# A change to a kernel

A Trainium2 kernel in raw Bass. Each change is traced through the code before it is run; then its result is given, and at the end why.

## The reference

~~~python
import numpy as np
import jax
import jax.numpy as jnp
def _softmax(x, axis=-1):
    return jax.nn.softmax(x, axis=axis)
def _gelu(x):
    return jax.nn.gelu(x, approximate=True)
def _silu(x):
    return jax.nn.silu(x)
def _sigmoid(x):
    return jax.nn.sigmoid(x)
def _layernorm(x, axis=-1, eps=1e-05):
    m = jnp.mean(x, axis=axis, keepdims=True)
    v = jnp.var(x, axis=axis, keepdims=True)
    return (x - m) / jnp.sqrt(v + eps)
def _scatter_add(tgt, idx, src, axis=0):
    return tgt.at[idx].add(src)
def _segment_sum(src, seg, n):
    return jax.ops.segment_sum(src, seg, n)
kernel_name = 'mk_rec_standalone_d1_rec_r8_596371'
def setup_inputs(seed: int=0):
    np.random.seed(seed)
    _w = jnp.asarray
    def _rec_inputs():
        import jax
        import jax.numpy as jnp
        _rk = jax.random.key(seed)
        r_state = -0.000928989 + 1.00043 * jax.random.normal(jax.random.fold_in(_rk, 1), (2048, 256), jnp.float32)
        r_token = jax.random.randint(jax.random.fold_in(_rk, 2), (2048,), 49, 31986, jnp.int32)
        return (r_state, r_token)
    r_state, r_token = _rec_inputs()
    def _L0_rec_setup():
        import jax, jax.numpy as jnp
        import numpy as np
        VOCAB = 4000
        HIDDEN = 256
        NLAYERS = 6
        BATCH = 512
        key = jax.random.key(seed)
        k1, k2, k3, k4 = jax.random.split(key, 4)
        state = jax.random.normal(k1, (BATCH, HIDDEN), dtype=jnp.float32)
        token = jax.random.randint(k2, (BATCH,), 0, VOCAB, dtype=jnp.int32)
        ih = jax.random.normal(k3, (NLAYERS, VOCAB, HIDDEN), dtype=jnp.float32) * 0.02
        hh = jax.random.normal(k4, (NLAYERS, HIDDEN, HIDDEN), dtype=jnp.float32) * 0.02
        return {'state': state, 'token': token, 'ih': ih, 'hh': hh}
    _L0_rec_all = _L0_rec_setup()
    _L0_rec_in = {k: v for k, v in _L0_rec_all.items() if k in ('ih', 'hh')}
    del _L0_rec_all
    return {'r_state': r_state, 'r_token': r_token, 'L0_rec_ih': _L0_rec_in['ih'], 'L0_rec_hh': _L0_rec_in['hh']}
def reference(r_state, r_token, L0_rec_ih, L0_rec_hh):
    import jax
    import jax.numpy as jnp
    def _L0_rec_ref(state, token, ih, hh):
        import jax, jax.numpy as jnp
        import numpy as np
        VOCAB = 4000
        HIDDEN = 256
        NLAYERS = 6
        BATCH = 512
        n_layers = ih.shape[0]
        for i in range(n_layers):
            gate = ih[i][token]
            state = jnp.tanh(state + jnp.matmul(state, hh[i]) * gate)
        return state
    y = _L0_rec_ref(r_state, r_token, L0_rec_ih, L0_rec_hh)
    return y
_drawn_inputs = setup_inputs
def setup_inputs(seed=0):
    import zlib
    import numpy as np
    out = dict(_drawn_inputs(seed))
    spreads = {}
    factors = {'L0_rec_ih': 3.854, 'L0_rec_hh': 3.835}
    for name, (base, spread) in spreads.items():
        noise = np.random.default_rng([zlib.crc32(name.encode()), seed]).standard_normal(out[name].shape)
        drawn = base * np.exp(spread * noise) if base else spread * noise
        out[name] = jnp.asarray(drawn.astype(out[name].dtype))
    for name, factor in factors.items():
        out[name] = (out[name] * factor).astype(out[name].dtype)
    return out
~~~

## The kernel

This version passes the check below.

~~~python
import concourse.bass as bass
from concourse import mybir
from contextlib import ExitStack
def gated_recurrence(nc, token, state_cols, state_rows, weights, gate_rows, out):
    fp32, fp16 = mybir.dt.float32, mybir.dt.float16
    i32, u32 = mybir.dt.int32, mybir.dt.uint32
    ALU = mybir.AluOpType
    ACT = mybir.ActivationFunctionType
    P = 128
    ROWS = token.shape[0]
    LAYERS, _, KC, HID = weights.shape
    VOCAB = gate_rows.shape[0] - (P - 1)
    TILES = ROWS // P
    PAIR = 2
    PAIRS = TILES // PAIR
    LAST = LAYERS - 1
    SPLIT = LAYERS - 1
    order = [(l, q) for l in range(LAYERS) for q in range(PAIRS)]
    at = {lq: i for i, lq in enumerate(order)}
    STEPS = len(order)
    END = STEPS - 1
    DMA_PAIRS = (1, 3, 5, 7)
    LAST_TURN = (LAST - 1, PAIRS - 1)
    TURN_LAG = 3
    HEAD_LAG, HEAD_ROWS_LAG = 3, 1
    REST_LAG, REST_ROWS_LAG = 4, 2
    LAST_ON_DVE = (3, 5, 6, 7)
    WHOLE = 3
    ACT_FILLS = {-1: (4, 6, 9, 11), 0: (13,), 1: (15,)}
    DVE_FILLS = {-1: (3, 5, 7, 8, 10, 12), 0: (14,)}
    GROUPS = ((0, 1), (1, SPLIT))
    SUMS_AT = {0: 0, 2: 1, 3: 2, 4: 3, 5: 4}
    TOTALS_AT = {3: 0, 8: 1}
    HEADS_AT = {3: 0, 9: 1, 17: 2, 25: 3, 33: 4}
    RESTS_AT = {4: 0, 10: 1, 18: 2, 26: 3, 34: 4}
    WARM = 9
    TOP = 14
    STATE_SCALE = float(2 ** 15)
    MANTISSA, BIAS = 23, 127
    INDEX_STEPS, SCALE_STEPS = 3, 4
    LOAD_LAG = 3
    PRODUCTS, TURNED, COPIES = 3, 2, 2
    def by_dma(i):
        return order[i][0] < LAST and order[i][1] in DMA_PAIRS and order[i] != LAST_TURN
    def by_pe(i):
        return order[i][0] < LAST and not by_dma(i)
    def on_pool(i):
        layer, q = order[i]
        return layer > 0 and not (layer == LAST and q in LAST_ON_DVE)
    def pe_turns(i):
        return sum(by_pe(n) for n in range(i + 1))
    def dma_turns(i):
        return sum(by_dma(n) for n in range(i + 1))
    def pool_adds(i):
        return sum(on_pool(n) for n in range(i + 1))
    def vector_adds(i):
        return i + 1 - pool_adds(i)
    def landed(l, q):
        return 16 * (l + 1)
    def cuts(i):
        return [slice(j, j + 1) for j in range(PAIR)] if i == END else [slice(0, PAIR)]
    with ExitStack() as ctx:
        def sb(name, shape, dt):
            return ctx.enter_context(nc.sbuf_tensor(name, shape, dt))
        def ps(name, shape, dt):
            return ctx.enter_context(nc.psum_tensor(name, shape, dt))
        def sem(name):
            return ctx.enter_context(nc.semaphore(name))
        state = sb("state", [P, TILES, HID], fp32)
        first_cols = sb("first_cols", [P, PAIRS, KC, PAIR * P], fp32)
        split_cols = sb("split_cols", [P, PAIRS, 2, PAIR, KC, P], fp16)
        split_rows = sb("split_rows", [P, PAIRS, 2, PAIR, HID], fp16)
        gates = sb("gates", [P, TILES, LAYERS, HID], fp32)
        last_row = sb("last_row", [P, LAYERS * HID], fp32)
        sums = sb("sums", [P, PAIRS, PAIR, HID], fp32)
        w_full = sb("w_full", [P, LAYERS, KC * HID], fp32)
        w_head = sb("w_head", [P, SPLIT, KC * HID], fp16)
        w_rest = sb("w_rest", [P, SPLIT, KC * HID], fp16)
        w_abs = sb("w_abs", [P, KC * HID], fp32)
        w_sum = sb("w_sum", [P, SPLIT], fp32)
        w_total = sb("w_total", [P, SPLIT], fp32)
        w_expo = sb("w_expo", [P, SPLIT], i32)
        w_up = sb("w_up", [P, SPLIT], i32)
        w_down = sb("w_down", [P, SPLIT], i32)
        ones = sb("ones", [P, P], fp32)
        ident = sb("ident", [P, P], fp32)
        tok = sb("tok", [P, TILES], i32)
        wrap = sb("wrap", [P, TILES], fp32)
        tok_wrapped = sb("tok_wrapped", [P, TILES], fp32)
        index = sb("index", [P, TILES], u32)
        limit = sb("limit", [P, 1], i32)
        limit_f = sb("limit_f", [P, 1], fp32)
        products = [ps(f"products{n}", [P, PAIR, HID], fp32) for n in range(PRODUCTS)]
        turned = [ps(f"turned{n}", [P, PAIR, KC, P], fp32) for n in range(TURNED)]
        copies = [ps(f"copies{n}", [P, PAIR, HID], fp32) for n in range(COPIES)]
        spare = ps("spare", [P, PAIR, HID], fp32)
        tok_in = sem("tok_in")
        last_in = sem("last_in")
        w_in = [sem(f"w_in{l}") for l in range(LAYERS)]
        cols_in = [sem(f"cols_in{q}") for q in range(PAIRS)]
        rows_in = [sem(f"rows_in{q}") for q in range(PAIRS)]
        gates_in = [sem(f"gates_in{q}") for q in range(PAIRS)]
        act_filled = sem("act_filled")
        vector_filled = sem("vector_filled")
        ident_zero = sem("ident_zero")
        ident_ready = sem("ident_ready")
        limit_ready = sem("limit_ready")
        ones_ready = sem("ones_ready")
        index_steps = sem("index_steps")
        scale_steps = sem("scale_steps")
        w_sum_ready = sem("w_sum_ready")
        total_ready = sem("total_ready")
        w_head_ready = sem("w_head_ready")
        w_rest_ready = sem("w_rest_ready")
        product_ready = sem("product_ready")
        gated_ready = sem("gated_ready")
        vector_added = sem("vector_added")
        pool_added = sem("pool_added")
        state_ready = sem("state_ready")
        turned_ready = sem("turned_ready")
        turned_in = [sem(f"turned_in{q}") for q in range(PAIRS)]
        copy_ready = sem("copy_ready")
        head_ready = sem("head_ready")
        rest_ready = sem("rest_ready")
        head_rows_ready = sem("head_rows_ready")
        rest_rows_ready = sem("rest_rows_ready")
        stored = sem("stored")
        def pair_rows(t, q):
            return t[:, PAIR * q:PAIR * (q + 1), :]
        def product_bank(i, cut):
            return spare if cut.stop - cut.start < PAIR and cut.start > 0 else products[i % PRODUCTS]
        def turned_bank(i):
            return turned[(pe_turns(i) - 1) % TURNED]
        def copy_bank(i):
            return copies[(dma_turns(i) - 1) % COPIES]
        block = ctx.enter_context(nc.Block())
        @block.sync
        def _(sp):
            def load_cols(q):
                sp.dma_start(first_cols[:, q].rearrange("p c r -> p (c r)"),
                             state_cols[q].rearrange("k c r -> k (c r)")).then_inc(cols_in[q], 16)
            def load_rows(q):
                sp.dma_start(pair_rows(state, q), pair_rows(state_rows, q)).then_inc(rows_in[q], 16)
            def load_weights(l):
                sp.dma_start(w_full[:, l], weights[l].rearrange("p c n -> p (c n)")).then_inc(w_in[l], 16)
            sp.dma_start(tok[:, :], token.rearrange("(p t) -> p t", t=TILES)).then_inc(tok_in, 16)
            sp.dma_start(last_row[:, :], gate_rows[VOCAB - 1:]).then_inc(last_in, 16)
            load_cols(0)
            load_weights(0)
            load_cols(1)
            load_rows(0)
            load_cols(2)
            for i in range(STEPS):
                if i + 3 < PAIRS:
                    sp.wait_ge(product_ready, i + 1)
                    load_cols(i + 3)
                    load_rows(i + 1)
                    load_weights(i + 1)
                elif i + 3 == PAIRS:
                    load_rows(i + 1)
                    load_rows(i + 2)
                if i >= LOAD_LAG and by_dma(i - LOAD_LAG):
                    q = order[i - LOAD_LAG][1]
                    sp.wait_ge(rest_rows_ready, dma_turns(i - LOAD_LAG))
                    sp.dma_start_transpose(split_cols[:, q].rearrange("p s j k r -> p (s j k) r"),
                                           split_rows[:, q].rearrange("p s j n -> p (s j n)")).then_inc(turned_in[q], 16)
            out_v = out.rearrange("(p t) h -> p t h", t=TILES)
            stores = 0
            for i in range(STEPS):
                layer, q = order[i]
                if layer == LAST:
                    for n, cut in enumerate(cuts(i)):
                        stores += 1
                        sp.wait_ge(state_ready, i + 1 + n)
                        sp.dma_start(pair_rows(out_v, q)[:, cut], pair_rows(state, q)[:, cut]).then_inc(stored, 16)
            sp.wait_ge(stored, 16 * stores)
        @block.gpsimd
        def _(pool):
            nc.gpsimd.iota(limit[:, :], pattern=[[0, 1]], base=VOCAB - 1, channel_multiplier=1).then_inc(limit_ready, 1)
            nc.gpsimd.memset(ident[:, :], 0.0).then_inc(ident_zero, 1)
            pool.wait_ge(ident_zero, 1)
            nc.gpsimd.affine_select(out=ident[:, :], in_=ident[:, :], compare_op=ALU.not_equal, fill=1.0,
                                    base=0, pattern=[[-1, P]], channel_multiplier=1).then_inc(ident_ready, 1)
            pool.wait_ge(index_steps, INDEX_STEPS)
            by_act = [t for tiles in ACT_FILLS.values() for t in tiles]
            by_vector = [t for tiles in DVE_FILLS.values() for t in tiles]
            for t in range(TILES):
                offset = bass.IndirectOffsetOnAxis(ap=index[:, t:t + 1], axis=0)
                row = gates[:, t].rearrange("p l h -> p (l h)")
                if t < WHOLE:
                    pool.indirect_dma_start(row, None, gate_rows, offset).then_inc(gates_in[t // PAIR], 16)
                    continue
                if t in by_act:
                    pool.wait_ge(act_filled, by_act.index(t) + 1)
                else:
                    pool.wait_ge(vector_filled, by_vector.index(t) + 1)
                pool.indirect_dma_start(row, None, gate_rows, offset, bounds_check=VOCAB - 1,
                                        oob_is_err=False).then_inc(gates_in[t // PAIR], 16)
            for i in range(STEPS):
                if on_pool(i):
                    q = order[i][1]
                    pool.wait_ge(gated_ready, i + 1)
                    nc.gpsimd.tensor_tensor(sums[:, q], sums[:, q], pair_rows(state, q),
                                            ALU.add).then_inc(pool_added, 1)
        @block.tensor
        def _(pe):
            def first_product(q, j, bank):
                for k in range(KC):
                    last = nc.tensor.matmul(bank[:, j, :], first_cols[:, q, k, j * P:(j + 1) * P],
                                            w_full[:, 0, k * HID:(k + 1) * HID],
                                            start=(k == 0), stop=(k == KC - 1))
                return last
            def split_product(l, q, j, bank):
                terms = [(s, w, k) for k in range(KC) for s, w in ((0, w_head), (0, w_rest), (1, w_head))]
                for n, (s, w, k) in enumerate(terms):
                    last = nc.tensor.matmul(bank[:, j, :], split_cols[:, q, s, j, k, :],
                                            w[:, l - 1, k * HID:(k + 1) * HID],
                                            start=(n == 0), stop=(n == len(terms) - 1))
                return last
            def product(i):
                layer, q = order[i]
                if layer == 0:
                    pe.wait_ge(cols_in[q], 16)
                    if i == 0:
                        pe.wait_ge(w_in[0], 16)
                elif by_dma(at[layer - 1, q]):
                    pe.wait_ge(turned_in[q], landed(layer - 1, q))
                else:
                    pe.wait_ge(rest_ready, pe_turns(at[layer - 1, q]))
                if layer > 0 and q == 0:
                    pe.wait_ge(w_rest_ready, layer)
                if i >= PRODUCTS:
                    pe.wait_ge(gated_ready, i + 1 - PRODUCTS)
                for cut in cuts(i):
                    bank = product_bank(i, cut)
                    for j in range(cut.start, cut.stop):
                        last = first_product(q, j, bank) if layer == 0 else split_product(layer, q, j, bank)
                    last.then_inc(product_ready, 1)
            def turn(i):
                q = order[i][1]
                pe.wait_ge(state_ready, i + 1)
                if pe_turns(i) > TURNED:
                    pe.wait_ge(rest_ready, pe_turns(i) - TURNED)
                for j in range(PAIR):
                    for k in range(KC):
                        last = nc.tensor.transpose(turned_bank(i)[:, j, k, :],
                                                   state[:, PAIR * q + j, k * P:(k + 1) * P], ident[:, :])
                last.then_inc(turned_ready, 1)
            def totals(group):
                lo, hi = GROUPS[group]
                pe.wait_ge(w_sum_ready, hi)
                nc.tensor.matmul(spare[:, 0, lo:hi], ones[:, :], w_sum[:, lo:hi],
                                 start=True, stop=True).then_inc(total_ready, 1)
            pe.wait_ge(ones_ready, 1)
            for _ in range(WARM):
                nc.tensor.matmul(spare[:, 0, 0:P], ones[:, :], ones[:, :], start=True, stop=True)
            pe.wait_ge(ident_ready, 1)
            for i in range(STEPS):
                product(i)
                if i in TOTALS_AT:
                    totals(TOTALS_AT[i])
                if i >= TURN_LAG and by_pe(i - TURN_LAG):
                    turn(i - TURN_LAG)
        @block.scalar
        def _(act):
            def fill(t):
                act.wait_ge(last_in, 16)
                nc.scalar.activation(gates[:, t].rearrange("p l h -> p (l h)"), last_row[:, :],
                                     ACT.Copy).then_inc(act_filled, 1)
            def w_sums(l):
                act.wait_ge(w_in[1 + l], 16)
                if l >= 1:
                    act.wait_ge(w_sum_ready, l)
                nc.scalar.activation(w_abs[:, :], w_full[:, 1 + l, :], ACT.Abs,
                                     accum_out=w_sum[:, l:l + 1]).then_inc(w_sum_ready, 1)
            def w_make_head(l):
                act.wait_ge(scale_steps, (1 if l == 0 else 2) * SCALE_STEPS)
                nc.scalar.activation(w_head[:, l, :], w_full[:, 1 + l, :], ACT.Copy,
                                     scale=w_up[:, :].bitcast(fp32)[:, l:l + 1]).then_inc(w_head_ready, 1)
            def make_head(i):
                q = order[i][1]
                act.wait_ge(turned_ready, pe_turns(i))
                nc.scalar.activation(split_cols[:, q, 0], turned_bank(i)[:, :, :, :], ACT.Copy,
                                     scale=STATE_SCALE).then_inc(head_ready, 1)
            def make_head_rows(i):
                q = order[i][1]
                act.wait_ge(copy_ready, dma_turns(i))
                nc.scalar.activation(split_rows[:, q, 0], copy_bank(i)[:, :, :], ACT.Copy,
                                     scale=STATE_SCALE).then_inc(head_rows_ready, 1)
            def new_state(i):
                q = order[i][1]
                if on_pool(i):
                    act.wait_ge(pool_added, pool_adds(i))
                else:
                    act.wait_ge(vector_added, vector_adds(i))
                for n, cut in enumerate(cuts(i)):
                    if n >= 1:
                        act.wait_ge(vector_added, vector_adds(i) + n)
                    nc.scalar.activation(pair_rows(state, q)[:, cut], sums[:, q, cut], ACT.Tanh).then_inc(state_ready, 1)
                if by_dma(i):
                    if dma_turns(i) > COPIES:
                        act.wait_ge(rest_rows_ready, dma_turns(i) - COPIES)
                    nc.scalar.activation(copy_bank(i)[:, :, :], sums[:, q], ACT.Tanh).then_inc(copy_ready, 1)
            for t in ACT_FILLS[-1]:
                fill(t)
            for i in range(STEPS):
                if i >= HEAD_LAG and by_pe(i - HEAD_LAG):
                    make_head(i - HEAD_LAG)
                if i >= HEAD_ROWS_LAG and by_dma(i - HEAD_ROWS_LAG):
                    make_head_rows(i - HEAD_ROWS_LAG)
                new_state(i)
                for t in ACT_FILLS.get(i, ()):
                    fill(t)
                if i in SUMS_AT:
                    w_sums(SUMS_AT[i])
                if i in HEADS_AT:
                    w_make_head(HEADS_AT[i])
        @block.vector
        def _(dve):
            def fill(t):
                dve.wait_ge(last_in, 16)
                nc.vector.tensor_copy(gates[:, t].rearrange("p l h -> p (l h)"),
                                      last_row[:, :]).then_inc(vector_filled, 1)
            def scales(group):
                lo, hi = GROUPS[group]
                done = group * SCALE_STEPS
                dve.wait_ge(total_ready, group + 1)
                nc.vector.tensor_scalar(w_total[:, lo:hi], spare[:, 0, lo:hi], 2.0 ** -90, None,
                                        ALU.max).then_inc(scale_steps, 1)
                dve.wait_ge(scale_steps, done + 1)
                nc.vector.tensor_scalar(w_expo[:, lo:hi], w_total[:, lo:hi].bitcast(i32), 0x7F800000, None,
                                        ALU.bitwise_and).then_inc(scale_steps, 1)
                dve.wait_ge(scale_steps, done + 2)
                nc.vector.tensor_scalar(w_up[:, lo:hi], w_expo[:, lo:hi], -1.0,
                                        float((2 * BIAS + TOP) << MANTISSA),
                                        ALU.mult, ALU.add).then_inc(scale_steps, 1)
                nc.vector.tensor_scalar(w_down[:, lo:hi], w_expo[:, lo:hi], -float((TOP + 15) << MANTISSA), None,
                                        ALU.add).then_inc(scale_steps, 1)
            def w_make_rest(l):
                dve.wait_ge(w_head_ready, l + 1)
                nc.vector.scalar_tensor_tensor(out=w_rest[:, l, :], in0=w_full[:, 1 + l, :],
                                               scalar=w_up[:, :].bitcast(fp32)[:, l:l + 1], in1=w_head[:, l, :],
                                               op0=ALU.mult, op1=ALU.subtract).then_inc(w_rest_ready, 1)
            def gated(i, n, cut):
                layer, q = order[i]
                dve.wait_ge(product_ready, i + 1 + n)
                if layer == 0:
                    dve.wait_ge(gates_in[q], 16 * PAIR)
                product = product_bank(i, cut)[:, cut]
                g = pair_rows(gates, q)[:, cut, layer, :]
                if layer == 0:
                    nc.vector.tensor_tensor(sums[:, q, cut], product, g, ALU.mult).then_inc(gated_ready, 1)
                else:
                    down = w_down[:, :].bitcast(fp32)[:, layer - 1:layer]
                    nc.vector.scalar_tensor_tensor(out=sums[:, q, cut], in0=product, scalar=down, in1=g,
                                                   op0=ALU.mult, op1=ALU.mult).then_inc(gated_ready, 1)
            def add_state(i, n, cut):
                layer, q = order[i]
                dve.wait_ge(gated_ready, i + 1 + n)
                if layer == 0:
                    dve.wait_ge(rows_in[q], 16)
                nc.vector.tensor_tensor(sums[:, q, cut], sums[:, q, cut], pair_rows(state, q)[:, cut],
                                        ALU.add).then_inc(vector_added, 1)
            def make_rest(i):
                q = order[i][1]
                dve.wait_ge(head_ready, pe_turns(i))
                nc.vector.scalar_tensor_tensor(out=split_cols[:, q, 1], in0=turned_bank(i)[:, :, :, :],
                                               scalar=STATE_SCALE, in1=split_cols[:, q, 0], op0=ALU.mult,
                                               op1=ALU.subtract).then_inc(rest_ready, 1)
            def make_rest_rows(i):
                q = order[i][1]
                dve.wait_ge(head_rows_ready, dma_turns(i))
                nc.vector.scalar_tensor_tensor(out=split_rows[:, q, 1], in0=copy_bank(i)[:, :, :], scalar=STATE_SCALE,
                                               in1=split_rows[:, q, 0], op0=ALU.mult,
                                               op1=ALU.subtract).then_inc(rest_rows_ready, 1)
            nc.vector.memset(ones[:, :], 1.0).then_inc(ones_ready, 1)
            dve.wait_ge(limit_ready, 1)
            nc.vector.tensor_copy(limit_f[:, :], limit[:, :]).then_inc(limit_ready, 1)
            dve.wait_ge(tok_in, 16)
            nc.vector.tensor_scalar(wrap[:, :], tok[:, :], 0.0, float(VOCAB), ALU.is_lt,
                                    ALU.mult).then_inc(index_steps, 1)
            dve.wait_ge(index_steps, 1)
            nc.vector.tensor_tensor(tok_wrapped[:, :], tok[:, :], wrap[:, :], ALU.add).then_inc(index_steps, 1)
            dve.wait_ge(index_steps, 2)
            dve.wait_ge(limit_ready, 2)
            nc.vector.tensor_scalar(index[:, :], tok_wrapped[:, :], 0.0, limit_f[:, 0:1], ALU.max,
                                    ALU.min).then_inc(index_steps, 1)
            for t in DVE_FILLS[-1]:
                fill(t)
            for i in range(STEPS):
                for n, cut in enumerate(cuts(i)):
                    gated(i, n, cut)
                    if n == 0 and i >= REST_LAG and by_pe(i - REST_LAG):
                        make_rest(i - REST_LAG)
                    if n == 0 and i >= REST_ROWS_LAG and by_dma(i - REST_ROWS_LAG):
                        make_rest_rows(i - REST_ROWS_LAG)
                    if not on_pool(i):
                        add_state(i, n, cut)
                for t in DVE_FILLS.get(i, ()):
                    fill(t)
                if i in TOTALS_AT:
                    scales(TOTALS_AT[i])
                if i in RESTS_AT:
                    w_make_rest(RESTS_AT[i])
def kernel(**inputs):
    import numpy as _np
    import concourse.bacc as _bacc
    from concourse import mybir as _mybir
    from concourse.bass_utils import run_bass_kernel_spmd as _run
    state = _np.asarray(inputs["r_state"])
    token = _np.asarray(inputs["r_token"])
    ih = _np.asarray(inputs["L0_rec_ih"])
    hh = _np.asarray(inputs["L0_rec_hh"])
    rows, hid = state.shape
    layers, vocab, _ = ih.shape
    tiles, chunks = rows // 128, hid // 128
    gate_rows = ih.transpose(1, 0, 2).reshape(vocab, layers * hid)
    gate_rows = _np.concatenate([gate_rows, _np.repeat(gate_rows[-1:], 127, axis=0)])
    host = {
        "token": token,
        "state_cols": state.reshape(128, tiles // 2, 2, chunks, 128).transpose(1, 4, 3, 2, 0).reshape(
            tiles // 2, 128, chunks, 256),
        "state_rows": state.reshape(128, tiles, hid),
        "weights": hh.reshape(layers, chunks, 128, hid).transpose(0, 2, 1, 3),
        "gate_rows": gate_rows,
    }
    nc = _bacc.Bacc("TRN2", target_bir_lowering=False, num_devices=1)
    arrays, args = {}, []
    for name, a in host.items():
        a = _np.ascontiguousarray(a)
        arrays[f"in_{name}"] = a
        args.append(nc.dram_tensor(f"in_{name}", a.shape, _mybir.dt.from_np(a.dtype), kind="ExternalInput").ap())
    args.append(nc.dram_tensor("out_0", (rows, hid), _mybir.dt.float32, kind="ExternalOutput").ap())
    gated_recurrence(nc, *args)
    r = _run(nc, [arrays], core_ids=[0])
    return r.results[0]["out_0"]
~~~

## The check

Each version is built for the chip and then run in the instruction-level simulator with its race detector on. The run must end, and the outputs must be finite and agree with the reference within bounds. A version can fail by a data race, a semaphore race, a deadlock, NaN or inf, wrong values, a read of memory that it has not written, or a refusal by the build. The simulator fills memory that was never written with NaN and refuses most reads of bytes that still belong to an earlier tile.

## Change 1, to the kernel above

~~~diff
--- before.py
+++ after.py
@@ -25,9 +25,9 @@
     HEAD_LAG, HEAD_ROWS_LAG = 3, 1
     REST_LAG, REST_ROWS_LAG = 4, 2
     LAST_ON_DVE = (3, 5, 6, 7)
-    WHOLE = 3
-    ACT_FILLS = {-1: (4, 6, 9, 11), 0: (13,), 1: (15,)}
-    DVE_FILLS = {-1: (3, 5, 7, 8, 10, 12), 0: (14,)}
+    WHOLE = 2
+    ACT_FILLS = {-1: (2, 4, 6, 8), 0: (10, 12), 1: (14,)}
+    DVE_FILLS = {-1: (3, 5, 7), 0: (9, 11), 1: (13, 15)}
     GROUPS = ((0, 1), (1, SPLIT))
     SUMS_AT = {0: 0, 2: 1, 3: 2, 4: 3, 5: 4}
     TOTALS_AT = {3: 0, 8: 1}
@@ -71,8 +71,9 @@
         split_cols = sb("split_cols", [P, PAIRS, 2, PAIR, KC, P], fp16)
         split_rows = sb("split_rows", [P, PAIRS, 2, PAIR, HID], fp16)
         gates = sb("gates", [P, TILES, LAYERS, HID], fp32)
-        last_row = sb("last_row", [P, LAYERS * HID], fp32)
+        last_rows = sb("last_rows", [P, LAYERS * HID], fp32)
         sums = sb("sums", [P, PAIRS, PAIR, HID], fp32)
+        last_row = sums[0:1, PAIRS - LAYERS // PAIR:].rearrange("p q j h -> p (q j h)")
         w_full = sb("w_full", [P, LAYERS, KC * HID], fp32)
         w_head = sb("w_head", [P, SPLIT, KC * HID], fp16)
         w_rest = sb("w_rest", [P, SPLIT, KC * HID], fp16)
@@ -91,11 +92,16 @@
         limit = sb("limit", [P, 1], i32)
         limit_f = sb("limit_f", [P, 1], fp32)
         products = [ps(f"products{n}", [P, PAIR, HID], fp32) for n in range(PRODUCTS)]
-        turned = [ps(f"turned{n}", [P, PAIR, KC, P], fp32) for n in range(TURNED)]
-        copies = [ps(f"copies{n}", [P, PAIR, HID], fp32) for n in range(COPIES)]
-        spare = ps("spare", [P, PAIR, HID], fp32)
+        turned0 = ps("turned0", [P, PAIR, KC, P], fp32)
+        copies0 = ps("copies0", [P, PAIR, HID], fp32)
+        later = ps("later", [P, 3, PAIR * HID], fp32)
+        turned = [turned0, later[:, 0, :].rearrange("p (j k r) -> p j k r", j=PAIR, k=KC)]
+        copies = [copies0, later[:, 1, :].rearrange("p (j h) -> p j h", j=PAIR)]
+        spare = later[:, 2, :].rearrange("p (j h) -> p j h", j=PAIR)
         tok_in = sem("tok_in")
         last_in = sem("last_in")
+        spread_ready = sem("spread_ready")
+        last_rows_ready = sem("last_rows_ready")
         w_in = [sem(f"w_in{l}") for l in range(LAYERS)]
         cols_in = [sem(f"cols_in{q}") for q in range(PAIRS)]
         rows_in = [sem(f"rows_in{q}") for q in range(PAIRS)]
@@ -131,8 +137,12 @@
             return spare if cut.stop - cut.start < PAIR and cut.start > 0 else products[i % PRODUCTS]
         def turned_bank(i):
             return turned[(pe_turns(i) - 1) % TURNED]
+        def totals_bank(group):
+            return spare if group > 0 else copies0
         def copy_bank(i):
             return copies[(dma_turns(i) - 1) % COPIES]
+        def all_filled(engine):
+            engine.wait_ge(vector_filled, sum(len(tiles) for tiles in DVE_FILLS.values()))
         block = ctx.enter_context(nc.Block())
         @block.sync
         def _(sp):
@@ -144,7 +154,7 @@
             def load_weights(l):
                 sp.dma_start(w_full[:, l], weights[l].rearrange("p c n -> p (c n)")).then_inc(w_in[l], 16)
             sp.dma_start(tok[:, :], token.rearrange("(p t) -> p t", t=TILES)).then_inc(tok_in, 16)
-            sp.dma_start(last_row[:, :], gate_rows[VOCAB - 1:]).then_inc(last_in, 16)
+            sp.dma_start(last_row, gate_rows[VOCAB - 1:VOCAB]).then_inc(last_in, 16)
             load_cols(0)
             load_weights(0)
             load_cols(1)
@@ -241,6 +251,8 @@
                 pe.wait_ge(state_ready, i + 1)
                 if pe_turns(i) > TURNED:
                     pe.wait_ge(rest_ready, pe_turns(i) - TURNED)
+                elif pe_turns(i) == TURNED:
+                    all_filled(pe)
                 for j in range(PAIR):
                     for k in range(KC):
                         last = nc.tensor.transpose(turned_bank(i)[:, j, k, :],
@@ -249,11 +261,17 @@
             def totals(group):
                 lo, hi = GROUPS[group]
                 pe.wait_ge(w_sum_ready, hi)
-                nc.tensor.matmul(spare[:, 0, lo:hi], ones[:, :], w_sum[:, lo:hi],
+                if group > 0:
+                    all_filled(pe)
+                nc.tensor.matmul(totals_bank(group)[:, 0, lo:hi], ones[:, :], w_sum[:, lo:hi],
                                  start=True, stop=True).then_inc(total_ready, 1)
             pe.wait_ge(ones_ready, 1)
             for _ in range(WARM):
-                nc.tensor.matmul(spare[:, 0, 0:P], ones[:, :], ones[:, :], start=True, stop=True)
+                nc.tensor.matmul(copies0[:, 0, 0:P], ones[:, :], ones[:, :], start=True, stop=True)
+            pe.wait_ge(last_in, 16)
+            for n in range(3):
+                nc.tensor.matmul(later[:, n, :], ones[0:1, :], last_row[:, n * PAIR * HID:(n + 1) * PAIR * HID],
+                                 start=True, stop=True).then_inc(spread_ready, 1)
             pe.wait_ge(ident_ready, 1)
             for i in range(STEPS):
                 product(i)
@@ -264,8 +282,8 @@
         @block.scalar
         def _(act):
             def fill(t):
-                act.wait_ge(last_in, 16)
-                nc.scalar.activation(gates[:, t].rearrange("p l h -> p (l h)"), last_row[:, :],
+                act.wait_ge(last_rows_ready, 3)
+                nc.scalar.activation(gates[:, t].rearrange("p l h -> p (l h)"), last_rows[:, :],
                                      ACT.Copy).then_inc(act_filled, 1)
             def w_sums(l):
                 act.wait_ge(w_in[1 + l], 16)
@@ -300,6 +318,10 @@
                 if by_dma(i):
                     if dma_turns(i) > COPIES:
                         act.wait_ge(rest_rows_ready, dma_turns(i) - COPIES)
+                    elif dma_turns(i) == COPIES:
+                        all_filled(act)
+                    else:
+                        act.wait_ge(scale_steps, 1)
                     nc.scalar.activation(copy_bank(i)[:, :, :], sums[:, q], ACT.Tanh).then_inc(copy_ready, 1)
             for t in ACT_FILLS[-1]:
                 fill(t)
@@ -318,14 +340,13 @@
         @block.vector
         def _(dve):
             def fill(t):
-                dve.wait_ge(last_in, 16)
                 nc.vector.tensor_copy(gates[:, t].rearrange("p l h -> p (l h)"),
-                                      last_row[:, :]).then_inc(vector_filled, 1)
+                                      later[:, :, :].rearrange("p b n -> p (b n)")).then_inc(vector_filled, 1)
             def scales(group):
                 lo, hi = GROUPS[group]
                 done = group * SCALE_STEPS
                 dve.wait_ge(total_ready, group + 1)
-                nc.vector.tensor_scalar(w_total[:, lo:hi], spare[:, 0, lo:hi], 2.0 ** -90, None,
+                nc.vector.tensor_scalar(w_total[:, lo:hi], totals_bank(group)[:, 0, lo:hi], 2.0 ** -90, None,
                                         ALU.max).then_inc(scale_steps, 1)
                 dve.wait_ge(scale_steps, done + 1)
                 nc.vector.tensor_scalar(w_expo[:, lo:hi], w_total[:, lo:hi].bitcast(i32), 0x7F800000, None,
@@ -385,6 +406,10 @@
             dve.wait_ge(limit_ready, 2)
             nc.vector.tensor_scalar(index[:, :], tok_wrapped[:, :], 0.0, limit_f[:, 0:1], ALU.max,
                                     ALU.min).then_inc(index_steps, 1)
+            for n in range(3):
+                dve.wait_ge(spread_ready, n + 1)
+                nc.vector.tensor_copy(last_rows[:, n * PAIR * HID:(n + 1) * PAIR * HID],
+                                      later[:, n, :]).then_inc(last_rows_ready, 1)
             for t in DVE_FILLS[-1]:
                 fill(t)
             for i in range(STEPS):
~~~

### Trace

**Step 1. Hunks in order.**
- `WHOLE` becomes 2, and the fill tables are split anew: ACT gets 2,4,6,8 / 10,12 / 14 and DVE gets 3,5,7 / 9,11 / 13,15.
- `last_rows` is a new SBUF tensor. `last_row` becomes a one-partition view of `sums`.
- PSUM: `turned0`, `copies0` and a three-bank `later` replace the two turned banks, two copy banks and spare.
- New semaphores: `spread_ready`, `last_rows_ready`.
- `totals_bank` sends group 0 to `copies0` and group 1 to `spare`. `all_filled` waits on `vector_filled`.
- SP loads a single row into `last_row`.
- PE: waits before the second turn and before totals group 1; warm-up goes into `copies0`; three spread matmuls go into `later`.
- ACT: `fill` reads `last_rows`. `new_state` gains waits before the copy, one of them `act.wait_ge(scale_steps, 1)`.
- DVE: fills read `later`; `scales` reads `totals_bank(group)`; three copies make `last_rows`.

**Step 2. Fill tables.** The row count is 2048, so TILES = 16 and PAIRS = 8. Tiles 0 and 1 are gathered whole. ACT fills 7 tiles and DVE fills 7, covering 2 to 15 once each. On Pool, t=2 waits `act_filled` 1, t=3 waits `vector_filled` 1, t=14 waits 7 and t=15 waits 7. The flattened lists stand in issue order, so each count names the right tile. Pair 0 needs only tiles 0 and 1, so `gated(0)` does not depend on a late fill. Pair 4 (tiles 8, 9) needs DVE's fill after trip 0, long before trip 4. No loop arises here.

**Step 3. The view `last_row`.** `PAIRS - LAYERS // PAIR` is 8 - 3 = 5, so the view takes pairs 5 to 7: 3 * 2 * 256 = 1536 elements, which equals `LAYERS * HID`. Do the first writes to those `sums` pairs come after the spread matmuls read them? The writer is DVE's `gated(5)`, and DVE has already passed `dve.wait_ge(spread_ready, n + 1)` up to 3. PE waits `last_in` 16 before reading. This access is ordered.

**Step 4. Spread matmuls.** `ones[0:1, :]` against 512 columns contracts over one partition and produces [128, 512] fp32, which is exactly one 2 KiB bank per n. The Trainium skill's PSUM page allows one bank per matmul. The PSUM total is 3 + 1 + 1 + 3 = 8 banks, which fits. `ones` is covered by `ones_ready`. DVE copies bank n only after `spread_ready` n+1, while PE may be writing bank n+1, a different bank. The DVE fill reads all three banks in one instruction; the skill's advanced page says TRN2 can read several PSUM banks in a single instruction.

**Step 5. ACT's fills.** `act.wait_ge(last_rows_ready, 3)` covers all three copies. DVE reaches them after the index work, which needs only `tok_in` and `limit_ready`. This start-up path closes without needing ACT.

**Step 6. Reuse of the `later` banks.** The second PE turn overwrites `later[:, 0]`, the second DMA copy overwrites `later[:, 1]`, and totals group 1 writes `spare`. Each follows `all_filled`, which waits for `vector_filled` 7. That count is reached after DVE trip 1. The second DMA turn is i=3 (layer 0, q=3), where ACT waits on DVE trip 1. DVE trip 1 needs `product_ready` 2, `gates_in[1]` and `rows_in[1]`, none of which comes from ACT trip 3. That wait is harmless.

**Step 7. The first DMA copy.** `by_dma(1)`: `order[1]` is (0, 1), layer 0 < 5, q = 1 is in `DMA_PAIRS`, and it is not `LAST_TURN` (4, 7). So it is true and `dma_turns(1)` = 1. In ACT's `new_state(1)`, 1 > 2 is false and 1 == 2 is false, so the `else` branch runs: `act.wait_ge(scale_steps, 1)`. It stands ahead of the Tanh that increments `copy_ready` to 1. The purpose is clear: totals group 0 sits in `copies0`, and DVE must have read it before ACT overwrites it. Can the wait be met?

**Step 8. Who raises `scale_steps`.** Only `scales` increments it, and its first call is on DVE after trip 3 (`TOTALS_AT = {3: 0, 8: 1}`). It needs `total_ready` 1. PE issues totals(0) after product(3), with `w_sum_ready` 1. ACT's w_sums(0) runs at the end of trip 0, before `new_state(1)`, so that input arrives. Product(3) needs `cols_in[3]` (SP after `product_ready` 1) and `gated_ready` 1. On the PE side the sum does get produced.

**Step 9. What DVE does before `scales(0)`.** `REST_ROWS_LAG` is 2.
- Trip 0: `gated(0)`, `add_state(0)`, fills 9 and 11.
- Trip 1: `gated(1)`, `add_state(1)`, fills 13 and 15.
- Trip 2: `by_dma(0)` is false, so there is no rest work; `gated(2)`, `add_state(2)`.
- Trip 3: `gated(3)`, then `make_rest_rows(1)` because `3 >= 2` and `by_dma(1)`, then `add_state(3)`, and only then `scales(0)`.

`make_rest_rows(1)` begins with `dve.wait_ge(head_rows_ready, dma_turns(i))`, which is 1.

**Step 10. Who raises `head_rows_ready` to 1.** It is ACT's `make_head_rows(1)`, run at ACT trip 2 since `HEAD_ROWS_LAG` is 1. It comes after `new_state(1)` in ACT's stream and itself waits `copy_ready` 1. Yet ACT stands inside `new_state(1)` at `scale_steps >= 1`. The cycle is: ACT trip 1 waits for DVE's `scales(0)`; DVE's `scales(0)` stands behind `make_rest_rows(1)`; that waits for ACT trip 2. Each engine runs its own instruction stream in order, so neither can step past its wait. Before the change ACT had no wait on the first copies, so the cycle is new.

**Step 11. The rest, briefly.** PE continues to product(3), totals(0) and turn(0), then stalls at product(6), which needs `gated_ready` 4 and gets it, and later on `gated_ready` 5, which never comes. `copies0` receives the warm-up and then totals(0) from the same engine. Nothing before the stall shows an unordered access, and the new operands are legal for their engines.

**Step 12. Weighing.** The cycle between ACT's `scale_steps` wait and DVE's `head_rows_ready` wait does not depend on timing; it is met on every schedule at trip 1 of ACT and trip 3 of DVE. No earlier build or race fault was found. The forecast is a deadlock.

Verdict before the run: it deadlocks (chance of passing: 3 in 100).

### Result

The version deadlocked.

~~~text
DeadlockException: Deadlock detected!
simulate(): machine quiescent with 10 timeline(s) still parked — deadlock:
  Core 0: ACT waits for DVE, DVE waits for ACT.
  Core 0: ACT is stuck at I-1060 (Activation, kernel.py:325): scale_steps (Sem141) is 0 and must be >= 1. DVE I-1347 (TensorScalarPtr, kernel.py:349) would add 1, but comes 3 instructions after I-1342, where DVE is stuck; 7 more instructions would add to it.
  Core 0: DVE is stuck at I-1342 (TensorScalarPtr, kernel.py:394): head_rows_ready (Sem163) is 0 and must be >= 1. ACT I-1064 (Activation, kernel.py:306) would add 1, but comes 2 instructions after I-1060, where ACT is stuck; 18 more instructions would add to it.
  Core 0: PL is stuck at I-203 (RegisterMove, just before kernel.py:207): act_filled (Sem134) is 6 and must be >= 7. ACT I-1062 (Activation, kernel.py:286) would add 1, but comes 1 instruction after I-1060, where ACT is stuck.
  Core 0: SP is stuck at I-80 (DmaTransposeAnt, kernel.py:175): rest_rows_ready (Sem164) is 0 and must be >= 1. DVE I-1342 (TensorScalarPtr, kernel.py:394) would add 1, but DVE is stuck at it; 18 more instructions would add to it.
  Core 0: PE is stuck at I
~~~

## Trying a fix

Step 10 already names the cycle: ACT I-1060 waits `scale_steps` 1, and DVE I-1342 waits `head_rows_ready` 1. The repair reverses the sharing of `copies0`: `totals(0)` follows `rest_rows_ready` 1, while copy three follows `w_make_head(0)`, which already waits `scale_steps` 4. The message's PE line is cut.

~~~diff
--- before.py
+++ after.py
@@ -264,4 +264,6 @@
                 if group > 0:
                     all_filled(pe)
+                else:
+                    pe.wait_ge(rest_rows_ready, 1)
                 nc.tensor.matmul(totals_bank(group)[:, 0, lo:hi], ones[:, :], w_sum[:, lo:hi],
                                  start=True, stop=True).then_inc(total_ready, 1)
@@ -321,6 +323,4 @@
                     elif dma_turns(i) == COPIES:
                         all_filled(act)
-                    else:
-                        act.wait_ge(scale_steps, 1)
                     nc.scalar.activation(copy_bank(i)[:, :, :], sums[:, q], ACT.Tanh).then_inc(copy_ready, 1)
             for t in ACT_FILLS[-1]:
~~~

ACT trip 2 now reaches `make_head_rows(1)`, so DVE trip 3 can finish `make_rest_rows(1)` and release PE, which has already issued product(3). Both readers of `copies0` are then done. The next copy there is i=5, after ACT's trip 3 wait for `scale_steps` 4. No bank is added. The remaining risk is a fault in the new spread matmuls or three-bank reads that the deadlock hid. Chance of passing: 86 in 100.

The patched version passed the check.

The run confirms that the cycle is gone and that the check finds no other fault behind it; the patched version was not run on a chip. The patch cures: `copies0` is still shared, with the copy first and group 0's total second. It gives up some freedom on PE, where turn(0) and product(4) now stand behind DVE's `make_rest_rows(1)`. No hunk was tested alone.

## Why change 1 failed

The deciding rule is a wait cycle in the code, with the Trainium skill's overview giving each engine its own instruction stream. Before the change, group 0's total went into `spare`, a bank that no copy uses, so ACT's first copy needed no wait for `scales`. The cycle does not depend on timing, so a chip would hang too (not run).

The trace in hindsight. Steps 7 to 10 decided it: they name both waits and the order of DVE trip 3.

Step 11 is false where PE "then stalls at product(6)". After product(5), PE issues turn(2), since 5 - `TURN_LAG` = 2 and `by_pe(2)` holds. That needs `state_ready` 3, while ACT, held inside `new_state(1)`, has raised it only to 2. So by the code PE parks at turn(2). The outcome is unaffected.

The first result settles the question of step 7, whether the wait can be met. It could not test step 6, whose reuses of the `later` banks lie beyond the stall. The patched version leaves those lines alone, and its pass bears step 6 out. No step rested on left-out lines.

To carry over. When a new wait is put ahead of an old producer, list what the awaited engine must pass before its increment, in its own issue order, and check that none of it waits, directly or through another engine, on the stalled engine's later instructions.
